# A change to a kernel

A Trainium2 kernel in Tile for eight cores. Each change is traced through the code before it is run; then its result is given, and at the end why.

## The inputs

From the reference program:

~~~python
kernel_name = 'mk_early_fusion_d1_tok_img1024_r4_b0065a'
~~~

The reference program's inputs, by name, type and shape, before any split over the cores:

~~~text
x: bfloat16 [16, 3, 112, 112]
txt: bfloat16 [16, 32, 256]
L0_tok_Wp: bfloat16 [768, 256]
L0_tok_bp: bfloat16 [256]
L0_tok_ln1_g: bfloat16 [768]
L0_tok_ln1_b: bfloat16 [768]
L0_tok_ln2_g: bfloat16 [256]
L0_tok_ln2_b: bfloat16 [256]
L0_attn_qkv_w: bfloat16 [3072, 256]
L0_attn_out_w: bfloat16 [256, 1024]
L0_attn_bias_p: bfloat16 [16, 1, 1]
L0_attn_bias_a: bfloat16 [16, 1, 1]
L0_attn_rope_freqs: bfloat16 [32]
L0_ffn_w_gate: bfloat16 [768, 256]
L0_ffn_w_up: bfloat16 [768, 256]
L0_ffn_w_down: bfloat16 [256, 768]
~~~

## The kernel

This version passes the check below.

~~~python
import math
from concourse import mybir, bass
BF = mybir.dt.bfloat16
F32 = mybir.dt.float32
I16 = mybir.dt.int16
U16 = mybir.dt.uint16
I32 = mybir.dt.int32
ALU = mybir.AluOpType
ACTF = mybir.ActivationFunctionType
AX = mybir.AxisListType
ET = mybir.EngineType
EIGHT = ("core_a", "core_b", "hbm")
GROUPS = [list(range(8))]
EPS = 1e-5
def input_shard_spec():
    return {
        "x": (EIGHT, None, None, None),
        "txt": (EIGHT, None, None),
        "L0_attn_qkv_w": (EIGHT, None),
        "L0_attn_out_w": (EIGHT, None),
        "L0_ffn_w_gate": (EIGHT, None),
        "L0_ffn_w_up": (EIGHT, None),
        "L0_ffn_w_down": (EIGHT, None),
    }
def raw(ap, dims, off=0):
    return bass.AP(ap.tensor, ap.offset + off, dims)
def bc(ap, axis, n):
    dims = [list(d) for d in ap.ap]
    dims.insert(axis, [0, n])
    return raw(ap, dims)
def kernel(tc, ins, outs):
    nc = tc.nc
    V, S, P, T = nc.vector, nc.scalar, nc.gpsimd, nc.tensor
    out = outs[0]
    with tc.sbuf_pool(name="sb", bufs=1) as sb, tc.psum_pool(name="ps", bufs=1) as ps, \
            tc.manual_schedule(engines={ET.PE, ET.Activation, ET.DVE, ET.Pool}):
        def st(shape, dt, name):
            return sb.tile(shape, dt, name=name)
        def pt(bank, shape, dt, name):
            return ps.tile(shape, dt, name=name, tag=f"b{bank}", bufs=1)
        def gather(dst, src):
            with tc.collective(replica_groups=GROUPS, shared_outs=[dst], sems=1) as cc:
                inc = cc.remote_dma_broadcast_einops(dst, src, remote_sem=cc.sems[0], repeat="R p f -> S p R f")
                cc.wait_inc(cc.sems[0], inc, acquire=[dst])
        idb = st([128, 128], BF, "idb")
        V.memset(idb[:], 0.0)
        P.affine_select(out=idb[:], in_=idb[:], compare_op=ALU.not_equal, fill=1.0, base=0,
                        pattern=[[-1, 128]], channel_multiplier=1)
        one = st([128, 256], BF, "one")
        V.memset(one[:], 1.0)
        xnat = st([42, 1792], BF, "xnat")
        nc.sync.dma_start(out=xnat[:], in_=ins["x"].rearrange("b c (hi ph) w -> (b c hi) (ph w)", ph=16))
        wqn = st([128, 3, 256], BF, "wqn")
        S.dma_start(out=wqn[:], in_=ins["L0_attn_qkv_w"].rearrange("(j p) d -> p j d", p=128))
        wp = st([128, 2, 3, 256], BF, "wp")
        nc.sync.dma_start(out=wp[:], in_=raw(ins["L0_tok_Wp"][:, :], [[768, 128], [384 * 256, 2], [1, 768]]))
        gb1 = st([128, 2, 2, 3], BF, "gb1")
        for i, nm in enumerate(["L0_tok_ln1_g", "L0_tok_ln1_b"]):
            P.dma_start(out=gb1[:, i], in_=raw(ins[nm][:], [[3, 128], [384, 2], [1, 3]]))
        frq = st([128, 1], BF, "frq")
        P.dma_start(out=frq[:], in_=raw(ins["L0_attn_rope_freqs"][:], [[0, 4], [1, 32], [1, 1]]))
        pab = st([81, 2, 16], BF, "pab")
        for i, nm in enumerate(["L0_attn_bias_p", "L0_attn_bias_a"]):
            nc.sync.dma_start(out=pab[:, i], in_=raw(ins[nm].rearrange("h a b -> (h a b)"), [[0, 81], [1, 16]]))
        bp = st([1, 256], BF, "bp")
        nc.sync.dma_start(out=bp[:], in_=ins["L0_tok_bp"][:].rearrange("(a d) -> a d", a=1))
        rows = st([98, 2, 256], BF, "rows")
        for i, nm in enumerate(["L0_tok_ln2_g", "L0_tok_ln2_b"]):
            nc.sync.dma_start(out=rows[:, i], in_=raw(ins[nm][:], [[0, 98], [1, 256]]))
        txt = st([64, 256], BF, "txt")
        nc.sync.dma_start(out=txt[:], in_=ins["txt"].rearrange("b s d -> (b s) d"))
        won = st([32, 1024], BF, "won")
        nc.sync.dma_start(out=won[:], in_=ins["L0_attn_out_w"][:, :])
        wgu = st([96, 2, 256], BF, "wgu")
        nc.sync.dma_start(out=wgu[:, 0], in_=ins["L0_ffn_w_gate"][:, :])
        nc.sync.dma_start(out=wgu[:, 1], in_=ins["L0_ffn_w_up"][:, :])
        wdn = st([128, 192], BF, "wdn")
        nc.sync.dma_start(out=wdn[:], in_=ins["L0_ffn_w_down"].rearrange("r (c i) -> (r c) i", c=4))
        pos = st([128, 81], F32, "pos")
        P.iota(pos[:], pattern=[[1, 81]], base=0, channel_multiplier=0, allow_small_or_imprecise_dtypes=True)
        dist = st([81, 81], F32, "dist")
        P.iota(dist[:], pattern=[[1, 81]], base=0, channel_multiplier=-1, allow_small_or_imprecise_dtypes=True)
        negsel = st([128, 4], F32, "negsel")
        V.memset(negsel[:], 0.0)
        kb8 = st([128, 16, 81], BF, "kb8")
        rlo = [st([128, 256], BF, f"rlo{i}") for i in range(2)]
        rhi = [st([128, 256], BF, f"rhi{i}") for i in range(2)]
        for i in range(2):
            P.memset(rhi[i][64:128].bitcast(F32), 0.0)
            P.memset(rlo[i][:].bitcast(F32), 0.0)
        P.memset(kb8[64:128], 0.0)
        for i in range(2):
            nc.sync.dma_start(out=rhi[i][49:81], in_=ins["txt"][i])
        wqs = [st([128, 384], BF, f"wqs{k}") for k in range(2)]
        wq = [st([128, 8, 384], BF, f"wq{k}") for k in range(2)]
        def enter(dsts):
            blk = tc.collective(replica_groups=GROUPS, shared_outs=dsts, sems=len(dsts))
            return blk, blk.__enter__()
        def send(cc, k, dst, src):
            return cc.remote_dma_broadcast_einops(dst, src, remote_sem=cc.sems[k], repeat="R p f -> S p R f")
        cw, ccw = enter([wq[0][:], wq[1][:]])
        epst = st([128, 1], F32, "epst")
        tiny = st([128, 1], BF, "tiny")
        mvf = st([81, 2, 2], F32, "mvf")
        mz = [st([128, 4, 81], BF, f"mz{u}") for u in range(2)]
        mx = [st([81, 4, 32], BF, f"mx{u}") for u in range(2)]
        idf = st([128, 128], F32, "idf")
        onef = st([4, 128], F32, "onef")
        mxx = st([128, 2], F32, "mxx")
        V.memset(epst[:], EPS)
        mhalf = st([128, 1], F32, "mhalf")
        V.memset(mhalf[:], -0.5)
        V.memset(tiny[:], 1.0 / 1024)
        V.memset(onef[:], 1.0)
        V.memset(mxx[:], 32767e-12)
        S.preload_act_table_set("trig_and_small")
        def ln_rstd(out_, var):
            S.activation(out_, var, ACTF.Ln, bias=epst[0:var.shape[0]])
            S.activation(out_, out_, ACTF.Exp, scale=-0.5)
        def pow_rstd(out_, var):
            V.tensor_scalar(out=var, in0=var, scalar1=EPS, scalar2=None, op0=ALU.add)
            P.tensor_tensor(out=out_, in0=var, in1=mhalf[0:var.shape[0]], op=ALU.pow)
        def warm(n, bank=7):
            wm = pt(bank, [128, 256], F32, "wm")
            for i in range(n):
                T.matmul(wm[:], lhsT=one[:, 0:128], rhs=one[:], start=True, stop=True)
        ch = [(h, c) for h in range(2) for c in range(3)]
        xr = [st([42, 7, 128], BF, f"xr{h}") for h in range(2)]
        ptx = [pt(2 + h, [128, 7, 42], BF, f"ptx{h}") for h in range(2)]
        ptr = [pt(k, [128, 384], BF, f"ptr{k}") for k in range(2)]
        xT = [st([128, 3, 98], BF, f"xT{h}") for h in range(2)]
        xsq = [st([128, 3, 98], BF, f"xsq{h}") for h in range(2)]
        xv = xnat[:].rearrange("p (h a w c) -> p h w a c", h=2, a=8, w=7)
        warm(12)
        V.tensor_copy(xr[0][:].rearrange("p w (a c) -> p w a c", a=8), xv[:, 0])
        S.copy(xr[1][:].rearrange("p w (a c) -> p w a c", a=8), xv[:, 1])
        for h in range(2):
            for w in range(7):
                T.transpose(ptx[h][:, w], xr[h][:, w], idb[0:42, 0:42])
            for j in range(3):
                T.transpose(ptr[h][:, j * 128:(j + 1) * 128], wqn[:, j, h * 128:(h + 1) * 128], idb[:])
        def xcopy(h, cp):
            for i in range(2):
                cp(xT[h][:, :, i * 49:(i + 1) * 49].rearrange("p c (q w) -> p c q w", q=7),
                   ptx[h][:].rearrange("p w (i c q) -> p i c q w", i=2, c=3)[:, i])
        def wcopy(k):
            S.copy(wqs[k][:].rearrange("p (n d h) -> p n d h", n=6, h=2), ptr[k][:].rearrange("p (n h d) -> p n d h", n=6, h=2))
        gf = st([128, 2, 3], F32, "gf")
        xg = [st([128, 3, 98], BF, f"xg{h}") for h in range(2)]
        V.scalar_tensor_tensor(out=dist[:], in0=dist[:], scalar=-1.0, in1=dist[:], op0=ALU.mult, op1=ALU.max)
        for u in range(2):
            V.memset(mx[u][:], 0.0)
        xcopy(0, V.tensor_copy)
        wcopy(0)
        xcopy(1, S.copy)
        wcopy(1)
        V.scalar_tensor_tensor(out=xsq[0][:], in0=xT[0][:], scalar=1024.0 / 768, in1=xT[0][:], op0=ALU.mult, op1=ALU.mult)
        S.activation(xsq[1][:], xT[1][:], ACTF.Square, scale=math.sqrt(1024.0 / 768))
        V.tensor_copy(gf[:], gb1[:, 0])
        for q, (h, c) in enumerate(ch):
            V.tensor_scalar(out=xg[h][:, c], in0=xT[h][:, c], scalar1=gf[:, h, c:c + 1], scalar2=None, op0=ALU.mult)
        warm(1)
        pc = pt(5, [98, 256], F32, "pc")
        for q, (h, c) in enumerate(ch):
            T.matmul(pc[:], lhsT=gb1[:, 0, h, c:c + 1].to_broadcast([128, 98]), rhs=wp[:, h, c], start=(q == 0), stop=(q == 5))
        pst = pt(4, [98, 2], F32, "pst")
        for q, (h, c) in enumerate(ch):
            T.matmul(pst[:, 0:1], lhsT=xT[h][:, c], rhs=one[:, 0:1], start=(q == 0), stop=(q == 5))
        for q, (h, c) in enumerate(ch):
            T.matmul(pst[:, 1:2], lhsT=xsq[h][:, c], rhs=tiny[:], start=(q == 0), stop=(q == 5))
        acc = pt(3, [98, 256], F32, "acc")
        for q, (h, c) in enumerate(ch):
            T.matmul(acc[:], lhsT=xg[h][:, c], rhs=wp[:, h, c], start=(q == 0), stop=(q == 5))
        pb = pt(6, [98, 256], F32, "pb")
        for q, (h, c) in enumerate(ch):
            T.matmul(pb[:], lhsT=gb1[:, 1, h, c:c + 1].to_broadcast([128, 98]), rhs=wp[:, h, c], start=(q == 0), stop=False)
        T.matmul(pb[:], lhsT=one[0:1, 0:98], rhs=bp[:], start=False, stop=True)
        colg = st([98, 256], F32, "colg")
        S.copy(colg[:], pc[:])
        wso = st([128, 256], BF, "wso")
        wo = st([128, 8, 256], BF, "wo")
        pwo = pt(2, [128, 256], BF, "pwo")
        wor = st([32, 1024], BF, "wor")
        S.copy(wor[:].rearrange("p (n d h) -> p n d h", n=16, h=2), won[:].rearrange("p (n h d) -> p n d h", n=16, h=2))
        for p in range(8):
            T.transpose(pwo[:, p * 32:(p + 1) * 32], wor[:, p * 128:(p + 1) * 128], idb[0:32, 0:32])
        S.copy(wso[:], pwo[:])
        incs = [send(ccw, k, wq[k][:], wqs[k][:]) for k in range(2)]
        pa = st([81, 2, 16], F32, "pa")
        pa8 = st([81, 16], F32, "pa8")
        for t in range(2):
            P.tensor_scalar(out=pa[:, t].rearrange("p (u j g) -> p u g j", u=2, j=4),
                            in0=pab[:, t].rearrange("p (u g j) -> p u g j", u=2, g=2), scalar1=0.01, scalar2=None, op0=ALU.max)
        P.tensor_scalar(out=pa8[:], in0=pa[:, 0], scalar1=-8.0, scalar2=None, op0=ALU.mult)
        for q in range(4):
            P.affine_select(out=negsel[:], in_=negsel[:], compare_op=ALU.not_equal, fill=-1.0, base=-32 * q, pattern=[[-1, 4]], channel_multiplier=1)
        kb = st([81, 16, 81], F32, "kb")
        def kb_mul(u):
            P.tensor_tensor(out=kb[:, u * 8:(u + 1) * 8], in0=bc(dist[:], 1, 8), in1=bc(pa[:, 1, u * 8:(u + 1) * 8], 2, 81), op=ALU.mult)
        def kb_ln(u):
            S.activation(kb[:, u * 8:(u + 1) * 8], kb[:, u * 8:(u + 1) * 8], ACTF.Ln, bias=1.0)
        def kb_scale(u):
            P.tensor_tensor(out=kb8[0:81, u * 8:(u + 1) * 8], in0=kb[:, u * 8:(u + 1) * 8], in1=bc(pa8[:, u * 8:(u + 1) * 8], 2, 81), op=ALU.mult)
        l1 = st([98, 4], F32, "l1")
        frf = st([128, 1], F32, "frf")
        ang = st([128, 81], F32, "ang")
        ki = st([128, 2, 81], I32, "ki")
        kf = st([128, 2, 81], F32, "kf")
        rd = st([128, 2, 81], F32, "rd")
        tabs = st([128, 2, 2, 81], BF, "tabs")
        b6B = st([64, 6], F32, "b6B")
        mvB = st([64, 2], F32, "mvB")
        xnB = st([64, 256], BF, "xnB")
        y = st([98, 256], F32, "y")
        a2 = bc(ang[:], 1, 2)
        V.tensor_copy(frf[:], frq[:])
        V.bn_stats(out=b6B[:], in_=txt[:])
        V.tensor_scalar(out=l1[:, 0:1], in0=pst[:, 0:1], scalar1=-1.0 / 768, scalar2=None, op0=ALU.mult)
        V.tensor_scalar(out=ang[:], in0=pos[:], scalar1=frf[:], scalar2=None, op0=ALU.mult)
        V.scalar_tensor_tensor(out=l1[:, 1:2], in0=l1[:, 0:1], scalar=l1[:, 0:1], in1=pst[:, 1:2], op0=ALU.mult, op1=ALU.subtract)
        V.tensor_scalar(out=ki[:, 0], in0=ang[:], scalar1=1.0 / (2 * math.pi), scalar2=0.25, op0=ALU.mult, op1=ALU.add)
        V.tensor_scalar(out=l1[:, 2:3], in0=l1[:, 1:2], scalar1=-1.0, scalar2=0.0, op0=ALU.mult, op1=ALU.max)
        V.tensor_scalar(out=ki[:, 1], in0=ang[:], scalar1=1.0 / (2 * math.pi), scalar2=0.0, op0=ALU.mult, op1=ALU.add)
        pow_rstd(l1[:, 3:4], l1[:, 2:3])
        V.tensor_copy(kf[:], ki[:])
        V.scalar_tensor_tensor(out=y[:], in0=colg[:], scalar=l1[:, 0:1], in1=acc[:], op0=ALU.mult, op1=ALU.add)
        V.scalar_tensor_tensor(out=rd[:], in0=kf[:], scalar=-6.28125, in1=a2, op0=ALU.mult, op1=ALU.add)
        V.scalar_tensor_tensor(out=y[:], in0=y[:], scalar=l1[:, 3:4], in1=pb[:], op0=ALU.mult, op1=ALU.add)
        V.scalar_tensor_tensor(out=rd[:], in0=kf[:], scalar=-(2 * math.pi - 6.28125), in1=rd[:], op0=ALU.mult, op1=ALU.add)
        b6 = st([98, 6], F32, "b6")
        mv2 = st([98, 2], F32, "mv2")
        V.bn_stats(out=b6[:], in_=y[:])
        V.tensor_scalar(out=rd[:, 0], in0=rd[:, 0], scalar1=0.5 * math.pi, scalar2=3.141592, op0=ALU.add, op1=ALU.min)
        V.bn_aggr(out=mv2[:], in_=b6[:])
        V.tensor_scalar(out=rd[:], in0=rd[:], scalar1=3.141592, scalar2=-3.141592, op0=ALU.min, op1=ALU.max)
        r2 = st([98, 2], F32, "r2")
        pow_rstd(r2[:, 0:1], mv2[:, 1:2])
        for i in range(2):
            S.activation(tabs[:, :, i], rd[:], ACTF.Sin)
        S.preload_act_table_set("natural_log_exp_and_others")
        V.scalar_tensor_tensor(out=y[:], in0=y[:], scalar=mv2[:, 0:1], in1=rows[:, 0], op0=ALU.subtract, op1=ALU.mult)
        kb_mul(0)
        V.bn_aggr(out=mvB[:], in_=b6B[:])
        pow_rstd(mvB[:, 1:2], mvB[:, 1:2])
        hA = st([98, 256], F32, "hA")
        V.scalar_tensor_tensor(out=hA[:], in0=y[:], scalar=r2[:, 0:1], in1=rows[:, 1], op0=ALU.mult, op1=ALU.add)
        mv3 = st([98, 2], F32, "mv3")
        b63 = st([98, 6], F32, "b63")
        V.bn_stats(out=b63[:], in_=hA[:])
        V.bn_aggr(out=mv3[:], in_=b63[:])
        ln_rstd(r2[:, 1:2], mv3[:, 1:2])
        xnA = st([98, 256], BF, "xnA")
        V.tensor_scalar(out=xnA[:], in0=hA[:], scalar1=mv3[:, 0:1], scalar2=r2[:, 1:2], op0=ALU.subtract, op1=ALU.mult)
        V.tensor_scalar(out=xnB[:], in0=txt[:], scalar1=mvB[:, 0:1], scalar2=mvB[:, 1:2], op0=ALU.subtract, op1=ALU.mult)
        kb_ln(0)
        hi = st([98, 256], BF, "hi")
        lo = st([98, 256], BF, "lo")
        S.copy(hi[:], hA[:])
        kb_mul(1)
        for k in range(2):
            ccw.wait_inc(ccw.sems[k], incs[k], acquire=[wq[k][:]])
        cw.__exit__(None, None, None)
        co_, cco = enter([wo[:]])
        inco = send(cco, 0, wo[:], wso[:])
        kb_scale(0)
        warm(21)
        def dequant_scales(src, nblk, n, name):
            sc = st([n, nblk], F32, name + "sc")
            inv = st([n, nblk], F32, name + "inv")
            V.tensor_reduce(out=sc[:], in_=src, axis=AX.X, op=ALU.max, apply_absolute_value=True)
            V.tensor_scalar(out=sc[:], in0=sc[:], scalar1=1.0 / 7.0, scalar2=1e-12, op0=ALU.mult, op1=ALU.max)
            V.reciprocal(out=inv[:], in_=sc[:])
            qi = st([n, nblk, 32], I16, name + "qi")
            return src, sc, inv, qi
        def dequant_q(src, sc, inv, qi):
            P.tensor_tensor(out=qi[:], in0=src, in1=bc(inv[:], 2, 32), op=ALU.mult)
            return sc, qi
        def dequant(nblk, n, name, sc, qi):
            dq = st([n, nblk, 32], BF, name + "dq")
            V.tensor_scalar(out=qi[:], in0=qi[:], scalar1=7.0, scalar2=-8.0, op0=ALU.min, op1=ALU.max)
            P.tensor_tensor(out=dq[:], in0=qi[:], in1=bc(sc[:], 2, 32), op=ALU.mult)
            return dq[:].rearrange("p b e -> p (b e)")
        xnT = st([128, 2, 2, 81], BF, "xnT")
        for nm, xn, n, o, w, bk in (("A", xnA, 98, 0, 49, 0), ("B", xnB, 64, 49, 32, 1)):
            px = pt(bk, [128, 2, 98], BF, "px" + nm)
            for k in range(2):
                T.transpose(px[:, k, 0:n], xn[:, k * 128:(k + 1) * 128], idb[0:n, 0:n])
            for k in range(2):
                V.tensor_copy(xnT[:, k, :, o:o + w], px[:, k, 0:n].rearrange("p (i t) -> p i t", i=2))
        dgs = dequant_scales(wgu[:].rearrange("p t (b e) -> p (t b) e", e=32), 16, 96, "dgu")
        for i in range(2):
            nc.sync.dma_start(out=rhi[i][0:49], in_=hi[i * 49:(i + 1) * 49])
        vv = st([81, 2, 16, 64], BF, "vv")
        OT = st([128, 8, 2, 81], BF, "OT")
        wqf = [w[:].rearrange("p r f -> p (r f)") for w in wq]
        wqx = [f.rearrange("p (n h) -> p n h", h=2) for f in wqf]
        qk = [st([128, 2, 2, 2, 2, 81], BF, f"qk{u}") for u in range(2)]
        rr = [st([128, 2, 2, 2, 2, 81], BF, f"rr{u}") for u in range(2)]
        ra = [st([128, 2, 2, 2, 2, 81], BF, f"ra{u}") for u in range(2)]
        rb = [st([128, 2, 2, 2, 2, 81], BF, f"rb{u}") for u in range(2)]
        ptl = [st([81, 4, 4, 81], BF, f"pt{u}") for u in range(2)]
        sbk = [None, None]
        tbk = [None, None]
        def project_qk(u):
            for t in range(2):
                for g in range(2):
                    pp = pt(u * 4 + t * 2 + g, [128, 2, 162], F32, "pp")
                    for h in range(2):
                        for k in range(2):
                            T.matmul(pp[:, h], lhsT=wqx[k][:, (t * 4 + u * 2 + g) * 128:(t * 4 + u * 2 + g + 1) * 128, h],
                                     rhs=xnT[:, k].rearrange("p i s -> p (i s)"), start=(k == 0), stop=(k == 1))
                    S.copy(qk[u][:, :, t, g].rearrange("p h i s -> p h (i s)"), pp[:])
        def project_v(u, imgs, banks):
            for i, b in zip(imgs, banks):
                pv = pt(b, [81, 512], F32, "pvp")
                for k in range(2):
                    T.matmul(pv[:], lhsT=xnT[:, k, i], rhs=wqf[k][:, 2048 + u * 512:2048 + (u + 1) * 512], start=(k == 0), stop=(k == 1))
                S.copy(vv[:, i, u * 8:(u + 1) * 8].rearrange("p h d -> p (h d)"), pv[:])
        def rope_mul(u, eng, dst, c, ts):
            for t in ts:
                tb = tabs[:, c].rearrange("p i s -> p (i s)")
                a, b, n = (dst[u][:, :, t], qk[u][:, :, t], 2) if t < 2 else (dst[u][:], qk[u][:], 4)
                f = "p h g i s -> p h g (i s)" if t < 2 else "p h t g i s -> p (h t) g (i s)"
                eng.tensor_tensor(out=a.rearrange(f), in0=b.rearrange(f), in1=bc(bc(tb, 1, 2), 1, n), op=ALU.mult)
        def rope_half(u, eng, dst, c, t, g):
            tb = tabs[:, c].rearrange("p i s -> p (i s)")
            f = "p h i s -> p h (i s)"
            eng.tensor_tensor(out=dst[u][:, :, t, g].rearrange(f), in0=qk[u][:, :, t, g].rearrange(f), in1=bc(tb, 1, 2), op=ALU.mult)
        def rope_add(u, ts, eng=(V, V)):
            for t in ts:
                x0, x1, y0, y1 = ((w[u][:, h, t] if t < 2 else w[u][:, h]) for w in (ra, rb) for h in range(2))
                r0, r1 = ((rr[u][:, h, t] if t < 2 else rr[u][:, h]) for h in range(2))
                eng[0].tensor_tensor(out=r0, in0=x0, in1=y1, op=ALU.subtract)
                eng[1].tensor_tensor(out=r1, in0=x1, in1=y0, op=ALU.add)
        def scores(u, lq, rq, banks, last, js=range(4)):
            for g in range(2):
                for i in range(2):
                    for h in range(2):
                        for j in js:
                            pr = slice(j * 32, (j + 1) * 32)
                            T.matmul(banks[j][:, g * 2 + i], lhsT=rr[u][pr, h, lq, g, i], rhs=rr[u][pr, h, rq, g, i],
                                     start=(g == 0 and i == 0 and h == 0), stop=False, skip_group_check=True)
            if last is not None:
                bias(u, banks, last, js)
        def bias(u, banks, last, js=range(4)):
            for j in js:
                T.matmul(banks[j][:], lhsT=idb[:, 0:81], rhs=bc(kb8[:, u * 8 + j * 2:u * 8 + j * 2 + 2], 2, 2),
                         start=False, stop=last, skip_group_check=True)
        def s_pass(u):
            sbk[u] = [pt(j, [81, 4, 81], F32, f"s{j}") for j in range(4)]
            scores(u, 0, 1, sbk[u], True)
        def row_max(u, js=range(4)):
            for j in js:
                V.tensor_reduce(out=mx[u][:, j, 0:4], in_=sbk[u][j][:], axis=AX.X, op=ALU.max)
        def neg_max_t(u, js, bank, spare=None, c=324):
            r = slice(32 * js[0], 32 * js[-1] + 32)
            if spare is None:
                pm = pt(bank, [128, 81], BF, "pm")[r]
            else:
                pm = spare[r, c:c + 42].bitcast(BF)[:, 0:81]
            T.transpose(pm, mx[u][:, js[0]:js[-1] + 1].rearrange("p j a -> p (j a)"), idb[0:81, 0:81])
            return pm
        def neg_max_m(u, js, pm):
            r = slice(32 * js[0], 32 * js[-1] + 32)
            V.tensor_tensor(out=mz[u][r], in0=bc(pm, 1, 4), in1=bc(negsel[r], 2, 81), op=ALU.mult)
        def t_pass(u, js=range(4)):
            if tbk[u] is None:
                tbk[u] = [None] * 4
            for j in js:
                tbk[u][j] = pt(j if u else 4 + j, [81, 4, 81], F32, f"t{j}")
            scores(u, 1, 0, tbk[u], None if u == 0 else False, js)
        def t_exp(u, js=range(4)):
            for j in js:
                r = slice(32 * j, 32 * j + 32)
                T.matmul(tbk[u][j][:], lhsT=one[r, 0:81], rhs=mz[u][r], start=False, stop=True, skip_group_check=True)
            for j in js:
                S.activation(ptl[u][:, j], tbk[u][j][:], ACTF.Exp, scale=0.125)
        lns = [[st([128, 4, 81], F32, f"lns{u}{i}") for i in range(2)] for u in range(2)]
        po = [[None] * 2, [None] * 2]
        pzs = [[None] * 2, [None] * 2]
        pot = [[None] * 2, [None] * 2]
        def warm_in(t, n):
            for i in range(n):
                T.matmul(t[:, 324:512], lhsT=one[:, 0:128], rhs=one[:, 0:188], start=True, stop=True)
        def pv_mm(u, i, jp):
            if jp == 0:
                if pot[u][i] is None:
                    pot[u][i] = pt(4 + i * 2, [128, 512], F32, "po")
                po[u][i] = pot[u][i][:, 0:324].rearrange("p (a s) -> p a s", a=4)
                pzs[u][i] = pt(5 + i * 2, [128, 4, 81], F32, "pz")
            for g in range(2):
                for e in range(2):
                    j = jp * 2 + e
                    pr = slice(e * 64, (e + 1) * 64)
                    T.matmul(pzs[u][i][pr, g * 2 + jp], lhsT=one[0:81, 0:64], rhs=ptl[u][:, j, g * 2 + i], start=True, stop=True)
                    T.matmul(po[u][i][pr, g * 2 + jp], lhsT=vv[:, i, u * 8 + g * 4 + j], rhs=ptl[u][:, j, g * 2 + i], start=True, stop=True)
        def pv_ln(u, jps=None):
            for f, sc_ in ((ACTF.Ln, 1.0), (ACTF.Exp, -1.0)):
                for i in range(2):
                    src = pzs[u][i] if f == ACTF.Ln else lns[u][i]
                    a, b = (x[:] if jps is None else x[:].rearrange("p (g j) s -> p g j s", j=2)[:, :, jps] for x in (lns[u][i], src))
                    S.activation(a, b, f, scale=sc_)
        def norm(u, i, jp=None):
            o, a, b = OT[:, u * 4:(u + 1) * 4, i], po[u][i], lns[u][i][:]
            if jp is not None:
                o, a, b = (x.rearrange("p (g j) s -> p g j s", j=2)[:, :, jp] for x in (o, a, b))
            V.tensor_tensor(out=o, in0=a, in1=b, op=ALU.mult)
        project_qk(0)
        project_qk(1)
        for t in range(2):
            rope_half(0, P, rb, 1, t, 0)
            rope_mul(0, V, ra, 0, [t])
            rope_half(0, V, rb, 1, t, 1)
            rope_add(0, [t])
        kb_ln(1)
        for t in range(2):
            rope_mul(1, P, rb, 1, [t])
        kb_scale(1)
        project_v(0, (0, 1), (4, 5))
        s_pass(0)
        t_pass(0)
        rope_mul(1, V, ra, 0, [2])
        row_max(0)
        pvt = [pt(i, [81, 512], F32, "pvp") for i in range(2)]
        for i in range(2):
            for k in range(2):
                T.matmul(pvt[i][:], lhsT=xnT[:, k, i], rhs=wqf[k][:, 2560:3072], start=(k == 0), stop=(k == 1))
                if i == 1 and k == 0:
                    pm0 = neg_max_t(0, range(4), 2)
            S.copy(vv[:, i, 8:16].rearrange("p h d -> p (h d)"), pvt[i][:])
        bias(0, tbk[0], False)
        rope_add(1, [0])
        neg_max_m(0, range(4), pm0)
        rope_add(1, [1], (P, V))
        dgq = dequant_q(*dgs)
        t_exp(0)
        s_pass(1)
        dns = dequant_scales(wdn[:].rearrange("p (b e) -> p b e", e=32), 6, 128, "ddn")
        V.tensor_tensor(out=lo[:], in0=hA[:], in1=hi[:], op=ALU.subtract)
        for i in range(2):
            nc.sync.dma_start(out=rlo[i][0:49], in_=lo[i * 49:(i + 1) * 49])
        dnq = dequant_q(*dns)
        dgu = dequant(16, 96, "dgu", *dgq)
        cco.wait_inc(cco.sems[0], inco, acquire=[wo[:]])
        co_.__exit__(None, None, None)
        A, B = range(0, 2), range(2, 4)
        row_max(1)
        for jp in range(2):
            pv_mm(0, 0, jp)
        pot[0][1] = pt(6, [128, 512], F32, "po")
        pmA = neg_max_t(1, A, 0, pot[0][1])
        for jp in range(2):
            pv_mm(0, 1, jp)
        pv_ln(0)
        neg_max_m(1, A, pmA)
        t_pass(1, A)
        pmB = neg_max_t(1, B, 0, pot[0][1], 366)
        t_exp(1, A)
        ddn = dequant(6, 128, "ddn", *dnq)
        norm(0, 0)
        neg_max_m(1, B, pmB)
        t_pass(1, B)
        norm(0, 1)
        t_exp(1, B)
        V.tensor_copy(idf[:], idb[:])
        h2b = [pt(i, [128, 512], F32, f"h2p{i}") for i in range(2)]
        h2p = [b[0:81, 0:256] for b in h2b]
        def project_out(i, ps_):
            for p in ps_:
                T.matmul(h2p[i], lhsT=OT[:, p, i], rhs=wo[:, :, p * 32:(p + 1) * 32], start=False, stop=(p == 7), skip_group_check=True)
        def residual(i):
            T.matmul(h2p[i], lhsT=idb[:, 0:81], rhs=rhi[i][:], start=True, stop=False, skip_group_check=True)
            T.matmul(h2p[i], lhsT=idb[:, 0:81], rhs=rlo[i][:], start=False, stop=False, skip_group_check=True)
        for i in range(2):
            pv_mm(1, i, 0)
        pv_ln(1, 0)
        wst = st([128, 16, 36], BF, "wst")
        wall = st([128, 8, 16, 36], BF, "wall")
        pw2 = h2b[0][:, 256:448].bitcast(BF)
        for t in range(4):
            T.transpose(pw2[:, t * 96:(t + 1) * 96], dgu[:, t * 128:(t + 1) * 128], idb[0:96, 0:96])
        pd2 = h2b[1][:, 256:448].rearrange("p (m q) -> p m q", m=6)
        for c in range(4):
            pick = raw(idb[:], [list(idb[:].ap[0]), [4, 32]], c)
            for m in range(6):
                T.matmul(pd2[c * 32:(c + 1) * 32, m], lhsT=ddn.rearrange("p (q m) -> p q m", m=6)[:, :, m], rhs=pick, start=True, stop=True)
        for i in range(2):
            pv_mm(1, i, 1)
        pv_ln(1, 1)
        V.tensor_copy(wst[:, :, 0:24].rearrange("p q (a m) -> p a q m", a=4), pw2.rearrange("p (a q m) -> p a q m", a=4, m=6))
        V.tensor_copy(wst[:, :, 24:36].rearrange("p q (m e) -> p m q e", m=6), pd2.rearrange("p m (q e) -> p m q e", e=2))
        g8 = st([128, 8, 2], F32, "g8")
        wallf = wall[:].rearrange("p r q x -> p r (q x)")
        cf, ccf = enter([wallf, g8[:]])
        incw = send(ccf, 0, wallf, wst[:].rearrange("p q x -> p (q x)"))
        for i in range(2):
            norm(1, i, 0)
        for i in range(2):
            norm(1, i, 1)
        for i in range(2):
            residual(i)
            project_out(i, (0, 1, 2, 3, 4, 6, 5, 7))
        h2 = st([81, 2, 256], F32, "h2")
        b6f = st([81, 2, 6], F32, "b6f")
        ab = [st([81, 256], F32, f"ab{i}") for i in range(2)]
        xn = [st([81, 256], F32, f"xn4{i}") for i in range(2)]
        dmx = st([81, 2], F32, "dmx")
        r4 = st([81, 2], F32, "r4")
        def xn_f(i):
            V.tensor_scalar(out=xn[i][:], in0=h2p[i], scalar1=mvf[:, i, 0:1], scalar2=r4[:, i:i + 1], op0=ALU.subtract, op1=ALU.mult)
        for i in range(2):
            V.bn_stats(out=b6f[:, i], in_=h2p[i])
            V.bn_aggr(out=mvf[:, i], in_=b6f[:, i])
            S.activation(ab[i][:], h2p[i], ACTF.Abs, scale=-1.0, bias=mvf[:, i, 0:1])
            ln_rstd(r4[:, i:i + 1], mvf[:, i, 1:2])
        V.tensor_reduce(out=dmx[:, 0:1], in_=ab[0][:], axis=AX.X, op=ALU.max)
        xn_f(0)
        V.tensor_reduce(out=dmx[:, 1:2], in_=ab[1][:], axis=AX.X, op=ALU.max)
        V.tensor_tensor(out=mxx[0:81], in0=dmx[:], in1=r4[:], op=ALU.mult)
        S.preload_act_table_set("sigmoid_and_others")
        xn_f(1)
        for i in range(2):
            S.copy(h2[:, i], h2p[i])
        warm(20, 6)
        px4 = [pt(2 + i, [128, 2, 82], F32, f"px4{i}") for i in range(2)]
        def xn_t(i):
            for k in range(2):
                T.transpose(px4[i][:, k, 0:81], xn[i][:, k * 128:(k + 1) * 128], idf[0:81, 0:81])
        xn_t(0)
        QM = 1.0 / 32767.0
        incg = send(ccf, 1, g8[:], mxx[:])
        ccf.wait_inc(ccf.sems[1], incg, acquire=[g8[:]])
        ccf.wait_inc(ccf.sems[0], incw, acquire=[wallf])
        cf.__exit__(None, None, None)
        g1 = st([128, 1], F32, "g1")
        V.tensor_reduce(out=g1[:], in_=g8[:], axis=AX.XY, op=ALU.max)
        pm1 = pt(7, [128, 128], F32, "pm1")
        T.transpose(pm1[:], g1[:].to_broadcast([128, 128]), idf[:])
        xn_t(1)
        gm = st([128, 1], F32, "gm")
        V.tensor_reduce(out=gm[:], in_=pm1[:], axis=AX.X, op=ALU.max)
        rg = st([128, 1], F32, "rg")
        V.reciprocal(out=rg[:], in_=gm[:])
        sx = st([128, 2], F32, "sx")
        ni = [st([128, 2, 81], I16, f"ni{i}") for i in range(2)]
        nT = [st([128, 2, 81], BF, f"nT{i}") for i in range(2)]
        flo = st([128, 4], F32, "flo")
        for i in range(2):
            V.tensor_scalar(out=ni[i][:], in0=px4[i][:, :, 0:81], scalar1=rg[:], scalar2=32767.0, op0=ALU.mult, op1=ALU.mult)
            V.tensor_copy(nT[i][:], ni[i][:])
        P.tensor_scalar(out=sx[:, 0:1], in0=gm[:], scalar1=QM, scalar2=None, op0=ALU.mult)
        P.tensor_scalar(out=sx[:, 1:2], in0=rg[:], scalar1=32767.0, scalar2=None, op0=ALU.mult)
        P.tensor_scalar(out=flo[:, 0:2], in0=sx[:, 1:2].to_broadcast([128, 2]), scalar1=1e-12, scalar2=None, op0=ALU.mult)
        P.tensor_scalar(out=flo[:, 2:3], in0=flo[:, 0:1], scalar1=32767.0, scalar2=None, op0=ALU.mult)
        P.tensor_scalar(out=flo[:, 3:4], in0=flo[:, 2:3], scalar1=sx[:, 1:2], scalar2=None, op0=ALU.mult)
        warm(5, 6)
        wgf = wall[:].rearrange("p r q x -> p (r q) x")
        e8 = [st([128, 8, 4], F32, f"e8{k}") for k in range(2)]
        ce, cce = enter([e[:] for e in e8])
        pgu = [[None] * 2, [None] * 2]
        for i in range(2):
            for t in range(2):
                pq = pt(4 + i * 2 + t, [128, 6, 81], F32, f"gu{t}{i}")
                for m in range(6):
                    for k in range(2):
                        T.matmul(pq[:, m], lhsT=wgf[:, :, (t * 2 + k) * 6 + m], rhs=nT[i][:, k], start=(k == 0), stop=(k == 1))
                pgu[t][i] = pq
        fl = "p m t -> p (m t)"
        warm(16, 0)
        lm = [st([128, 2, 2], F32, f"lm{k}") for k in range(2)]
        gs = [pgu[0][c][:].rearrange(fl) for c in range(2)]
        us = [pgu[1][c][:].rearrange(fl) for c in range(2)]
        sg, ag, au, sl, pr = ([st([128, 486], F32, f"{n}{c}") for c in range(2)] for n in ("sg", "ag", "au", "sl", "pr"))
        for c in range(2):
            for m, src in enumerate((gs[c], us[c])):
                V.tensor_reduce(out=lm[0][:, m, c:c + 1], in_=src, axis=AX.X, op=ALU.max, apply_absolute_value=True)
            S.activation(ag[c][:], gs[c], ACTF.Abs)
            S.activation(sg[c][:], gs[c], ACTF.Sigmoid, scale=sx[:, 0:1])
            S.activation(au[c][:], us[c], ACTF.Abs)
        def silu_max(c):
            V.tensor_tensor_reduce(out=sl[c][:], in0=ag[c][:], in1=sg[c][:], scale=1.0, scalar=flo[:, 2:3], op0=ALU.mult, op1=ALU.max, accum_out=lm[1][:, 0, c:c + 1])
        def prod_max(c):
            V.tensor_tensor_reduce(out=pr[c][:], in0=au[c][:], in1=sl[c][:], scale=1.0, scalar=flo[:, 3:4], op0=ALU.mult, op1=ALU.max, accum_out=lm[1][:, 1, c:c + 1])
        e1 = [st([128, 2], F32, f"e1{k}") for k in range(2)]
        em = [st([128, 2], F32, f"em{k}") for k in range(2)]
        pe = [pt(2 + k, [128, 2, 128], F32, f"pe{k}") for k in range(2)]
        sc = st([128, 4], F32, "sc")
        ri = st([128, 4], F32, "ri")
        def rank_max(k):
            V.tensor_reduce(out=e1[k][:], in_=e8[k][:].rearrange("p r (m c) -> p m r c", c=2), axis=AX.XY, op=ALU.max)
            for m in range(2):
                T.transpose(pe[k][:, m], e1[k][:, m:m + 1].to_broadcast([128, 128]), idf[:])
        def part_max(k):
            V.tensor_reduce(out=em[k][:], in_=pe[k][:], axis=AX.X, op=ALU.max)
        def scales():
            V.scalar_tensor_tensor(out=sc[:, 0:2], in0=em[0][:], scalar=QM, in1=flo[:, 0:2], op0=ALU.mult, op1=ALU.max)
            V.reciprocal(out=ri[:, 0:2], in_=sc[:, 0:2])
        co = st([128, 5], F32, "co")
        gq, uq, g2, oi = ([st([128, 486], I16, f"{n}{c}") for c in range(2)] for n in ("gq", "uq", "g2", "oi"))
        sf = [st([128, 486], F32, f"sf{c}") for c in range(2)]
        sq = [st([128, 486], U16, f"sq{c}") for c in range(2)]
        oT = [st([128, 6, 81], BF, f"oT{c}") for c in range(2)]
        ince = send(cce, 0, e8[0][:], lm[0][:].rearrange("p m c -> p (m c)"))
        cce.wait_inc(cce.sems[0], ince, acquire=[e8[0][:]])
        silu_max(0)
        silu_max(1)
        rank_max(0)
        prod_max(0)
        prod_max(1)
        part_max(0)
        scales()
        ince = send(cce, 1, e8[1][:], lm[1][:].rearrange("p m c -> p (m c)"))
        P.tensor_scalar(out=co[:, 0:1], in0=sc[:, 0:1], scalar1=sx[:, 0:1], scalar2=None, op0=ALU.mult)
        for c in range(2):
            S.activation(gq[c][:], gs[c], ACTF.Copy, scale=ri[:, 0:1])
            S.activation(sf[c][:], gq[c][:], ACTF.Sigmoid, scale=co[:, 0:1])
        V.tensor_scalar(out=co[:, 4:5], in0=sc[:, 0:1], scalar1=32767.0 / 65536, scalar2=None, op0=ALU.mult)
        S.activation(uq[1][:], us[1], ACTF.Copy, scale=ri[:, 1:2])
        def f_sq(c):
            V.tensor_scalar(out=sq[c][:], in0=sf[c][:], scalar1=65536.0, scalar2=65535.0, op0=ALU.mult, op1=ALU.min)
        cce.wait_inc(cce.sems[1], ince, acquire=[e8[1][:]])
        ce.__exit__(None, None, None)
        warm(13, 0)
        rank_max(1)
        V.tensor_scalar(out=uq[0][:], in0=us[0], scalar1=ri[:, 1:2], scalar2=None, op0=ALU.mult)
        part_max(1)
        f_sq(0)
        V.reciprocal(out=ri[:, 2:4], in_=em[1][:])
        V.tensor_tensor(out=co[:, 1:2], in0=ri[:, 2:3], in1=co[:, 4:5], op=ALU.mult)
        V.tensor_scalar(out=co[:, 2:3], in0=em[1][:, 0:1], scalar1=sc[:, 1:2], scalar2=ri[:, 3:4], op0=ALU.mult, op1=ALU.mult)
        warm(18, 0)
        chunks = ((0, 0, 81), (1, 0, 81))
        fo = st([81, 2, 256], BF, "fo")
        gat = [st([81, 8, 256], BF, f"gat{i}") for i in range(2)]
        pds = [pt(k, [81, 256], F32, f"pd{k}") for k in range(2)]
        def tok(t, c, a, b):
            return t[c][:].rearrange("p (m t) -> p m t", m=6)[:, :, a:b]
        def down(k):
            c, a, b = chunks[k]
            for m in range(6):
                T.matmul(pds[k][a:b], lhsT=oT[c][:, m, a:b], rhs=wgf[:, :, 24 + m * 2:26 + m * 2], start=(m == 0), stop=(m == 5))
        def finish(k):
            c, a, b = chunks[k]
            V.scalar_tensor_tensor(out=fo[a:b, c], in0=pds[k][a:b], scalar=co[a:b, 3:4], in1=h2[a:b, c], op0=ALU.mult, op1=ALU.add)
        def requant(k):
            c, a, b = chunks[k]
            V.scalar_tensor_tensor(out=tok(g2, c, a, b), in0=tok(gq, c, a, b), scalar=co[:, 1:2], in1=tok(sq, c, a, b), op0=ALU.mult, op1=ALU.mult)
            if k == 0:
                f_sq(1)
                P.tensor_scalar(out=co[:, 3:4], in0=em[1][:, 1:2], scalar1=sx[:, 0:1], scalar2=sx[:, 0:1], op0=ALU.mult, op1=ALU.mult)
                P.tensor_scalar(out=co[:, 3:4], in0=co[:, 3:4], scalar1=QM, scalar2=None, op0=ALU.mult)
            V.scalar_tensor_tensor(out=tok(oi, c, a, b), in0=tok(g2, c, a, b), scalar=co[:, 2:3], in1=tok(uq, c, a, b), op0=ALU.mult, op1=ALU.mult)
            if c:
                V.tensor_copy(oT[c][:, :, a:b], tok(oi, c, a, b))
            else:
                S.copy(oT[c][:, :, a:b], tok(oi, c, a, b))
            down(k)
        requant(0)
        requant(1)
        finish(0)
        finish(1)
        chunks = ((0, 0, 81), (1, 0, 64), (1, 64, 81))
        with tc.collective(replica_groups=GROUPS, shared_outs=[gat[c][a:b] for c, a, b in chunks], sems=3) as cc:
            incs = [cc.remote_dma_broadcast_einops(gat[c][a:b], fo[a:b, c], remote_sem=cc.sems[k], repeat="R p f -> S p R f")
                    for k, (c, a, b) in enumerate(chunks)]
            for k, (c, a, b) in enumerate(chunks):
                cc.wait_inc(cc.sems[k], incs[k], acquire=[gat[c][a:b]])
        for k, (c, a, b) in enumerate(chunks):
            dst = raw(out[:, :, :], [[256, b - a], [2 * 81 * 256, 8], [1, 256]], (c * 81 + a) * 256)
            (nc.scalar if k == 1 else nc.sync).dma_start(out=dst, in_=gat[c][a:b])
~~~

## The check

Each version is built for the chip and then run in the instruction-level simulator with its race detector on. The run must end, and the outputs must be finite and agree with the reference within bounds. A version can fail by a data race, a semaphore race, a deadlock, NaN or inf, wrong values, a read of memory that it has not written, or a refusal by the build. The simulator fills memory that was never written with NaN and refuses most reads of bytes that still belong to an earlier tile. Tile gives a tile its slot at its first write; tiles of one tag take their slots in the order in which the code first writes them, while other ready work may be reordered; a deadlock over slots is found when the kernel is built.

## Change 1, to the kernel above

~~~diff
--- before.py
+++ after.py
@@ -82,13 +82,16 @@
         P.iota(dist[:], pattern=[[1, 81]], base=0, channel_multiplier=-1, allow_small_or_imprecise_dtypes=True)
         negsel = st([128, 4], F32, "negsel")
         V.memset(negsel[:], 0.0)
-        kb8 = st([128, 16, 81], BF, "kb8")
+        for q in range(4):
+            P.affine_select(out=negsel[:], in_=negsel[:], compare_op=ALU.not_equal, fill=-1.0, base=-32 * q, pattern=[[-1, 4]], channel_multiplier=1)
+        kb8f = st([128, 1296], BF, "kb8")
+        kb8 = kb8f[:].rearrange("p (h k) -> p h k", h=16)
         rlo = [st([128, 256], BF, f"rlo{i}") for i in range(2)]
         rhi = [st([128, 256], BF, f"rhi{i}") for i in range(2)]
         for i in range(2):
             P.memset(rhi[i][64:128].bitcast(F32), 0.0)
             P.memset(rlo[i][:].bitcast(F32), 0.0)
-        P.memset(kb8[64:128], 0.0)
+        P.memset(kb8f[64:128].bitcast(F32), 0.0)
         for i in range(2):
             nc.sync.dma_start(out=rhi[i][49:81], in_=ins["txt"][i])
         wqs = [st([128, 384], BF, f"wqs{k}") for k in range(2)]
@@ -192,8 +195,6 @@
             P.tensor_scalar(out=pa[:, t].rearrange("p (u j g) -> p u g j", u=2, j=4),
                             in0=pab[:, t].rearrange("p (u g j) -> p u g j", u=2, g=2), scalar1=0.01, scalar2=None, op0=ALU.max)
         P.tensor_scalar(out=pa8[:], in0=pa[:, 0], scalar1=-8.0, scalar2=None, op0=ALU.mult)
-        for q in range(4):
-            P.affine_select(out=negsel[:], in_=negsel[:], compare_op=ALU.not_equal, fill=-1.0, base=-32 * q, pattern=[[-1, 4]], channel_multiplier=1)
         kb = st([81, 16, 81], F32, "kb")
         def kb_mul(u):
             P.tensor_tensor(out=kb[:, u * 8:(u + 1) * 8], in0=bc(dist[:], 1, 8), in1=bc(pa[:, 1, u * 8:(u + 1) * 8], 2, 81), op=ALU.mult)
@@ -222,6 +223,7 @@
         V.tensor_scalar(out=l1[:, 2:3], in0=l1[:, 1:2], scalar1=-1.0, scalar2=0.0, op0=ALU.mult, op1=ALU.max)
         V.tensor_scalar(out=ki[:, 1], in0=ang[:], scalar1=1.0 / (2 * math.pi), scalar2=0.0, op0=ALU.mult, op1=ALU.add)
         pow_rstd(l1[:, 3:4], l1[:, 2:3])
+        kb_mul(0)
         V.tensor_copy(kf[:], ki[:])
         V.scalar_tensor_tensor(out=y[:], in0=colg[:], scalar=l1[:, 0:1], in1=acc[:], op0=ALU.mult, op1=ALU.add)
         V.scalar_tensor_tensor(out=rd[:], in0=kf[:], scalar=-6.28125, in1=a2, op0=ALU.mult, op1=ALU.add)
@@ -239,7 +241,6 @@
             S.activation(tabs[:, :, i], rd[:], ACTF.Sin)
         S.preload_act_table_set("natural_log_exp_and_others")
         V.scalar_tensor_tensor(out=y[:], in0=y[:], scalar=mv2[:, 0:1], in1=rows[:, 0], op0=ALU.subtract, op1=ALU.mult)
-        kb_mul(0)
         V.bn_aggr(out=mvB[:], in_=b6B[:])
         pow_rstd(mvB[:, 1:2], mvB[:, 1:2])
         hA = st([98, 256], F32, "hA")
@@ -249,13 +250,14 @@
         V.bn_stats(out=b63[:], in_=hA[:])
         V.bn_aggr(out=mv3[:], in_=b63[:])
         ln_rstd(r2[:, 1:2], mv3[:, 1:2])
+        V.tensor_scalar(out=xnB[:], in0=txt[:], scalar1=mvB[:, 0:1], scalar2=mvB[:, 1:2], op0=ALU.subtract, op1=ALU.mult)
         xnA = st([98, 256], BF, "xnA")
         V.tensor_scalar(out=xnA[:], in0=hA[:], scalar1=mv3[:, 0:1], scalar2=r2[:, 1:2], op0=ALU.subtract, op1=ALU.mult)
-        V.tensor_scalar(out=xnB[:], in0=txt[:], scalar1=mvB[:, 0:1], scalar2=mvB[:, 1:2], op0=ALU.subtract, op1=ALU.mult)
         kb_ln(0)
         hi = st([98, 256], BF, "hi")
         lo = st([98, 256], BF, "lo")
         S.copy(hi[:], hA[:])
+        kb_ln(1)
         kb_mul(1)
         for k in range(2):
             ccw.wait_inc(ccw.sems[k], incs[k], acquire=[wq[k][:]])
@@ -263,6 +265,7 @@
         co_, cco = enter([wo[:]])
         inco = send(cco, 0, wo[:], wso[:])
         kb_scale(0)
+        kb_scale(1)
         warm(21)
         def dequant_scales(src, nblk, n, name):
             sc = st([n, nblk], F32, name + "sc")
@@ -281,7 +284,7 @@
             P.tensor_tensor(out=dq[:], in0=qi[:], in1=bc(sc[:], 2, 32), op=ALU.mult)
             return dq[:].rearrange("p b e -> p (b e)")
         xnT = st([128, 2, 2, 81], BF, "xnT")
-        for nm, xn, n, o, w, bk in (("A", xnA, 98, 0, 49, 0), ("B", xnB, 64, 49, 32, 1)):
+        for nm, xn, n, o, w, bk in (("B", xnB, 64, 49, 32, 1), ("A", xnA, 98, 0, 49, 0)):
             px = pt(bk, [128, 2, 98], BF, "px" + nm)
             for k in range(2):
                 T.transpose(px[:, k, 0:n], xn[:, k * 128:(k + 1) * 128], idb[0:n, 0:n])
@@ -411,11 +414,10 @@
             rope_half(0, P, rb, 1, t, 0)
             rope_mul(0, V, ra, 0, [t])
             rope_half(0, V, rb, 1, t, 1)
-            rope_add(0, [t])
-        kb_ln(1)
+        rope_add(0, [0])
+        rope_add(0, [1])
         for t in range(2):
             rope_mul(1, P, rb, 1, [t])
-        kb_scale(1)
         project_v(0, (0, 1), (4, 5))
         s_pass(0)
         t_pass(0)
@@ -514,10 +516,10 @@
             S.activation(ab[i][:], h2p[i], ACTF.Abs, scale=-1.0, bias=mvf[:, i, 0:1])
             ln_rstd(r4[:, i:i + 1], mvf[:, i, 1:2])
         V.tensor_reduce(out=dmx[:, 0:1], in_=ab[0][:], axis=AX.X, op=ALU.max)
-        xn_f(0)
         V.tensor_reduce(out=dmx[:, 1:2], in_=ab[1][:], axis=AX.X, op=ALU.max)
         V.tensor_tensor(out=mxx[0:81], in0=dmx[:], in1=r4[:], op=ALU.mult)
         S.preload_act_table_set("sigmoid_and_others")
+        xn_f(0)
         xn_f(1)
         for i in range(2):
             S.copy(h2[:, i], h2p[i])
@@ -624,10 +626,10 @@
         rank_max(1)
         V.tensor_scalar(out=uq[0][:], in0=us[0], scalar1=ri[:, 1:2], scalar2=None, op0=ALU.mult)
         part_max(1)
-        f_sq(0)
         V.reciprocal(out=ri[:, 2:4], in_=em[1][:])
         V.tensor_tensor(out=co[:, 1:2], in0=ri[:, 2:3], in1=co[:, 4:5], op=ALU.mult)
         V.tensor_scalar(out=co[:, 2:3], in0=em[1][:, 0:1], scalar1=sc[:, 1:2], scalar2=ri[:, 3:4], op0=ALU.mult, op1=ALU.mult)
+        f_sq(0)
         warm(18, 0)
         chunks = ((0, 0, 81), (1, 0, 81))
         fo = st([81, 2, 256], BF, "fo")
~~~

### Trace

1. Hunks in order.
 - `negsel` selects move up beside `V.memset(negsel[:], 0.0)`. `kb8` becomes a view of a flat tile `kb8f` [128, 1296], and its memset goes through a float32 bitcast.
 - The old `negsel` selects are removed.
 - `kb_mul(0)` moves up behind the first `pow_rstd`, and its old place is removed.
 - `xnB` is computed before `xnA`.
 - `kb_ln(1)` is placed ahead of `kb_mul(1)`; `kb` columns 8:16.
 - `kb_scale(1)` is placed behind `kb_scale(0)`.
 - The transposes of B now precede those of A; tags b1 and b0.
 - Both `rope_add(0, ...)` calls follow the loop; the late `kb_ln(1)` and `kb_scale(1)` are removed.
 - `xn_f(0)` moves behind the `mxx` product.
 - `f_sq(0)` moves behind the `co` instructions.

2. `negsel`: does a select read it unwritten? `V.memset(negsel[:], 0.0)` stands directly above the four selects. Its first reader is `neg_max_m`, far below. Tile orders DVE to Pool through the tile, so the memset is the line that closes it.

3. `kb8f`: 1296 bfloat16 are 2592 bytes, or 648 float32 words, so the bitcast is whole. The bytes equal 16·81·2 of the former tile, so space is unchanged. The memset covers partitions 64 to 127, and `kb_scale` later writes `kb8[0:81, ...]` over 64 to 80. Both are Pool instructions on the same tile, in that code order. `bias` reads `kb8[:, u*8+j*2 : ...+2]` as a view of [128, 2, 81]; the rearranged AP takes the same slicing. Partitions 0 to 63 come from `kb_scale`, 81 to 127 from the memset: all 128 covered.

4. `kb_mul(0)` early: it reads `dist` and `pa[:, 1, 0:8]`. `dist` is finished by the `V.scalar_tensor_tensor` with `op1=ALU.max` above; `pa` by the `P.tensor_scalar` loop over t. `kb` is created just before the helpers. Every operand has an earlier writer.

5. `xnB` early: `mvB` has `bn_aggr` and `pow_rstd` above it, and `txt` is loaded by DMA. Swapping the px loop takes b1 first, then b0; the previous holders `ptr1` and `ptr0` were last read in `wcopy`. Those last reads stand ahead of the px loop, so no slot cycle arises. Columns 49:81 and 0:49 of `xnT` stay disjoint.

6. `kb` second half: who writes columns 8:16 before `kb_ln(1)` reads them? The new order is `kb_mul(0)`, `kb_ln(0)`, `S.copy(hi...)`, `kb_ln(1)`, `kb_mul(1)`, `kb_scale(0)`, `kb_scale(1)`.
 - With u = 0, `kb_mul` writes `kb[:, 0:8]`, and `kb_ln(0)` reads and writes that range.
 - With u = 1, `kb_ln` issues `S.activation(kb[:, 8:16], kb[:, 8:16], ACTF.Ln, bias=1.0)`. The only producer of those 8·81 float32 values per partition is `kb_mul(1)`, which comes on the next line.
 - `kb` is allocated once in a bufs=1 pool under its own name, and nothing initialises the upper half.

7. Could ordering repair it? Dependencies follow the order of the code, so `kb_mul(1)` on Pool is a later write and waits for the activation as a write after read. No edge makes the activation wait for it. The slot of `kb` exists from `kb_mul(0)`, so the build has an address for the tile. The activation therefore reads 648 unwritten values per partition on 81 partitions, filled with NaN.

8. What follows if that read were let through? `kb_mul(1)` overwrites the range with dist·a, so the NaN is erased. `kb_scale(1)` then multiplies by -8p without the logarithm, and with the late `kb_ln(1)` gone, heads 8 to 15 get a linear bias instead of -p·ln(1 + a·d). Finite but wrong biases would reach `bias(1, ...)`.

9. Remaining places.
 - Rope: the u=0 halves of `ra` and `rb` are all written in the loop before `rope_add(0, [0])` and `[1]`.
 - `xn_f(0)` reads `h2p[0]`, `mvf` and `r4[:, 0:1]`, all written above, and its first reader `xn_t(0)` is still later.
 - `f_sq(0)` writes `sq[0]` before `requant(0)` reads it; `sf[0]` is earlier.

10. Weighing: the one fault is `kb_ln(1)` ahead of `kb_mul(1)`, and it is certain on every schedule. The unwritten read is met first; the missing logarithm would appear only at the output comparison. The expected failure is a read of never-written memory at that activation, with wrong values or a NaN report as the weaker alternatives.

Verdict before the run: it reads memory that it has not written, or goes out of bounds (chance of passing: 3 in 100).

### Result

The version read memory that it had not written, or went out of bounds.

~~~text
concourse.bass_interp.WorkerFailure: Worker process crashed during simulation: 1 (exit code 1), 2 (exit code 1), 3 (exit code 1), 4 (exit code 1), 5 (exit code 1)
Worker 1 raised RuntimeError: Attempt to read data for sbuf tensor kb_317 (id: 58) accessed memory that's uninitialized
(The other workers' errors are in this exception's `raised`, and on stderr.)
~~~

## Trying a fix

Steps 6 and 7 found this fault. The message's `kb_317` is the tile `kb`, and the uninitialized read is the one `kb_ln(1)` makes of columns 8:16 ahead of `kb_mul(1)`. The repair has to put the product before the logarithm, both still ahead of `kb_scale(1)`.

~~~diff
--- before.py
+++ after.py
@@ -258,6 +258,6 @@
         lo = st([98, 256], BF, "lo")
         S.copy(hi[:], hA[:])
+        kb_mul(1)
         kb_ln(1)
-        kb_mul(1)
         for k in range(2):
             ccw.wait_inc(ccw.sems[k], incs[k], acquire=[wq[k][:]])
~~~

With the two lines swapped, `kb_mul(1)` writes columns 8:16, the activation waits for it, and `kb_scale(1)` then reads the logarithm, so heads 8 to 15 get their bias back. No tile is added. The other moves keep writers before readers: `negsel`, `xnB`, `rope_add`, `xn_f(0)` and `f_sq(0)`. The remaining risk is the flat `kb8f` view and its float32 bitcast of 648 words, which looks sound. Chance of passing: 91 in 100.

The patched version was refused by the build.

~~~text
(TensorTensor: I-610)Source Kernel "test_kernel:timed_kernel"File "kernel.py",line 279 [ERROR] [NCC_EBIR028] Integer TensorTensor operation mult requires matching dtypes for all operands, got in0=bfloat16 in1=float32 out=int16 - All operands of an integer TensorTensor operation on Pool must have the same dtype. Shift operations are the exception where in1 (shift amount) must be uint32.
~~~

### A second try, on top of the first

The first fault is gone: no uninitialized `kb` is reported, and a build refusal now shows. Counting from the second hunk of `dequant_scales`, line 279 is the Pool product in `dequant_q`. Its operands are in0=bfloat16 (`src`, a view of `wgu` or `wdn`), in1=float32 (`inv`) and out=int16 (`qi`), as printed. Change 1 moved nothing there, so no line of it set this off; why the first kernel passed with the same line is not shown. The product in `dequant` mixes int16 `qi`, float32 `sc` and bfloat16 `dq` on Pool, likely the next refusal. Both need a form without an integer Pool TensorTensor. `requant` already mixes integer and float operands in a Vector `scalar_tensor_tensor`, so that form, with scalar 1.0, serves both.

~~~diff
--- before.py
+++ after.py
@@ -277,10 +277,10 @@
             return src, sc, inv, qi
         def dequant_q(src, sc, inv, qi):
-            P.tensor_tensor(out=qi[:], in0=src, in1=bc(inv[:], 2, 32), op=ALU.mult)
+            V.scalar_tensor_tensor(out=qi[:], in0=src, scalar=1.0, in1=bc(inv[:], 2, 32), op0=ALU.mult, op1=ALU.mult)
             return sc, qi
         def dequant(nblk, n, name, sc, qi):
             dq = st([n, nblk, 32], BF, name + "dq")
             V.tensor_scalar(out=qi[:], in0=qi[:], scalar1=7.0, scalar2=-8.0, op0=ALU.min, op1=ALU.max)
-            P.tensor_tensor(out=dq[:], in0=qi[:], in1=bc(sc[:], 2, 32), op=ALU.mult)
+            V.scalar_tensor_tensor(out=dq[:], in0=qi[:], scalar=1.0, in1=bc(sc[:], 2, 32), op0=ALU.mult, op1=ALU.mult)
             return dq[:].rearrange("p b e -> p (b e)")
         xnT = st([128, 2, 2, 81], BF, "xnT")
~~~

No Pool `tensor_tensor` with an integer operand remains; the others take float32 or bfloat16. Multiplying by 1.0 changes no value, and the products stay 3-D like those on `rd`. No tile is added, and each Vector product still follows its inputs and precedes its readers, so no wait cycle arises. The risks are a different rounding into int16 on the Vector engine and a further build rule that the refusal hid. Chance of passing: 84 in 100.

The patched version passed the check.

The passing run confirms the swap and the two rewritten products together; the patched version was not run on a chip. The second try called the first fault gone because no uninitialized `kb` was reported. The refused build shows no simulator run, so that silence proved nothing; only the last run bears the swap out. The last patch, with the swap, cures the unwritten read and clears the dtype refusal. Change 1 otherwise stays. The products in `dequant_q` and `dequant` leave Pool for Vector. No run tested the `dequant` product alone, so its need stays unproven, and the reason the first kernel passed stays open. The second try's words that no line of change 1 set the refusal off go too far: the diff shows only that the change left the refused line as it was.

## Why change 1 failed

The rule that decides the first fault is that most reads need an earlier write of the same bytes through the same tile; it comes from the check's text and the message. In the passing kernel `kb_mul(1)` stood above the late `kb_ln(1)`, which protected the upper half of `kb`.

The second rule comes from the build's message: an integer TensorTensor multiply on Pool needs one dtype for all operands. Change 1 left that product as it was, and nothing printed shows what let the first kernel past the rule.

A chip would be harmed by the first fault (not run): the garbage logarithm would be overwritten, and `kb_scale(1)` would then scale dist·a without its logarithm, so heads 8 to 15 would get a wrong bias.

The trace in hindsight. The forecast was right for change 1. Step 6 decided it by asking who writes columns 8:16 before `kb_ln(1)`, and step 7 showed that no edge makes the activation wait. Recounted: 8·81 = 648 values, 1296·2 = 2592 bytes, 648 words; all hold. One phrase of step 2 is false, that the first reader of `negsel` is `neg_max_m`: the four selects read `negsel` themselves through `in_=`, so `neg_max_m` is only the first reader after them, and the memset covers both.

The trace did not weigh the operand dtypes on Pool in `dequant_q`, which the change left alone; that refusal showed only in the first try. Step 8 was reached by no run and follows from the code alone. The patched version does not have the missing logarithm, because `kb_ln(1)` now stands between `kb_mul(1)` and `kb_scale(1)`.

To carry over. When calls on parts of one tile are moved singly, list for each part the producer, the in-place transform and the consumer in code order; a first part that is right proves nothing for the second.
